# A change to a kernel

A Trainium2 kernel in Tile for eight cores. Each change is traced through the code before it is run; then its result is given, and at the end why.

## The inputs

From the reference program:

~~~python
kernel_name = 'mk_adj_preln_d1_adj_256_281715'
_drawn_inputs = setup_float32
def setup_float32(seed: int = 0):
    np.random.seed(seed)
    _w = jnp.asarray
    def _rec_inputs():
        import jax
        import jax.numpy as jnp
        _gk = jax.random.key(0)
        x = -0.0005207 + 1.001 * jax.random.normal(jax.random.fold_in(_gk, 1), (8192, 256), jnp.float32)
        _a = jax.random.bernoulli(jax.random.fold_in(_gk, 2), 0.00195312, (8192, 8192))
        _a = jnp.logical_or(_a, jnp.eye(8192, dtype=bool))
        _af = _a.astype(jnp.float32)
        adj = _af
        return x, adj
    x, adj = _rec_inputs()
    def _L0_gnn_setup():
        import jax, jax.numpy as jnp
        import numpy as np
        N = 8192
        F = 256
        NEG_INF = -9000000000000000.0
        ALPHA = 0.2
        THRESH = 1e-06
        key = jax.random.key(0)
        k1, k2, k3, k4 = jax.random.split(key, 4)
        x = jax.random.normal(k1, (N, F), jnp.float32)
        h0 = jax.random.normal(k2, (N, F), jnp.float32)
        limit = float(np.sqrt(6.0 / (2 * F + 1)) * 1.414)
        a = jax.random.uniform(k3, (2 * F, 1), jnp.float32, -limit, limit)
        temp = jnp.zeros((5,), jnp.float32)
        adj = jax.random.bernoulli(k4, 0.005, (N, N)).astype(jnp.float32)
        adj = jnp.maximum(adj, jnp.eye(N, dtype=jnp.float32))
        return {'x': x, 'h0': h0, 'a': a, 'temp': temp, 'adj': adj, 'l': 1}
    _L0_gnn_all = _L0_gnn_setup()
    _L0_gnn_in = {k: v for k, v in _L0_gnn_all.items() if k in ('h0', 'a', 'temp', )}
    del _L0_gnn_all
    return {
        "x": x,
        "adj": adj,
        "L0_gnn_h0": _L0_gnn_in["h0"],
        "L0_gnn_a": _L0_gnn_in["a"],
        "L0_gnn_temp": _L0_gnn_in["temp"],
    }
def setup_float32(seed=0):
    import zlib
    import numpy as np
    out = dict(_drawn_inputs(seed))
    spreads = {'L0_gnn_temp': (0.0, 0.8)}
    factors = {}
    for name, (base, spread) in spreads.items():
        noise = np.random.default_rng([zlib.crc32(name.encode()), seed]).standard_normal(out[name].shape)
        drawn = base * np.exp(spread * noise) if base else spread * noise
        out[name] = jnp.asarray(drawn.astype(out[name].dtype))
    for name, factor in factors.items():
        out[name] = (out[name] * factor).astype(out[name].dtype)
    return out
def setup_inputs():
    return {k: jnp.asarray(v).astype(jnp.bfloat16) for k, v in setup_float32(0).items()}
~~~

## The kernel

This version passes the check below.

~~~python
import math
import concourse.tile as tile
from concourse import bass, mybir
F32 = mybir.dt.float32
BF = mybir.dt.bfloat16
I16 = mybir.dt.int16
I32 = mybir.dt.int32
A = mybir.AluOpType
AF = mybir.ActivationFunctionType
AX = mybir.AxisListType
P = 128
F = 256
T = 8
R = 8
C = 64
HW = 258
EPS = 1e-5
THRESH = 1e-6
CLAMP = 20.0
LSC = -53.0 * math.log(2.0)
ND = 3
NSTEP = 8
def input_shard_spec():
    rows = ("core_a", "core_b", "hbm")
    return {
        "x": (rows, None),
        "adj": (rows, None),
        "L0_gnn_h0": (rows, None),
    }
def kernel(tc: tile.TileContext, ins: dict, outs: list) -> None:
    nc = tc.nc
    x, adj, h0, a_in, temp = (
        ins["x"], ins["adj"], ins["L0_gnn_h0"], ins["L0_gnn_a"], ins["L0_gnn_temp"])
    out = outs[0]
    groups = [list(range(8))]
    E = mybir.EngineType
    with tc.manual_schedule(engines={E.PE, E.Activation, E.DVE}), tc.sbuf_pool(name="wp", bufs=1) as wp, tc.sbuf_pool(name="cp", bufs=1) as cp, \
            tc.sbuf_pool(name="hp", bufs=1) as hp:
        W = [wp.tile([P, 8, T * P], BF, name=f"W{s}") for s in range(NSTEP)]
        rbc = cp.tile([P, T * P], BF, name="rbc")
        ident = cp.tile([P, P], F32, name="ident")
        identb = cp.tile([P, P], BF, name="identb")
        onec = cp.tile([P, 1], F32, name="onec")
        onesb = cp.tile([P, 32], BF, name="onesb")
        pack = cp.tile([P, 16], BF, name="pack")
        sel = cp.tile([P, 4], F32, name="sel")
        avec = cp.tile([P, C], F32, name="avec")
        bvec = cp.tile([P, C], F32, name="bvec")
        msgf = cp.tile([P, T * HW // 2], F32, name="msgf")
        coe = cp.tile([P, 8], F32, name="coe")
        kk = cp.tile([P, 8], F32, name="kk")
        inv = cp.tile([P, T], F32, name="inv")
        rs = cp.tile([P, T], F32, name="rs")
        cst = cp.tile([P, 8], F32, name="cst")
        iv2, kr = kk[:, 4:8], cst[:, 4:8]
        msg = msgf[:].bitcast(BF)
        hv = msg.rearrange("p (t d) -> p t d", d=HW)
        hallf = hp.tile([P, R, T * HW // 2], F32, name="hallf")
        hall = hallf[:].bitcast(BF)
        def hslice(c):
            return hall[:, c // T, (c % T) * HW:(c % T) * HW + 257]
        def chunk_f32(q):
            return hallf[:, 2 * q:2 * q + 2, :].rearrange("p a b -> p (a b)").rearrange("p (r f) -> p r f", r=R)
        natd_cm = tc.sbuf_pool(name="natd", bufs=5, side="right")
        natd = natd_cm.__enter__()
        with tc.sbuf_pool(name="natp", bufs=5) as natp, \
                tc.psum_pool(name="trp", bufs=2) as trp, tc.psum_pool(name="pkp", bufs=2) as pkp:
            def pkslot():
                return pkp.tile([P, P], F32, name="pk")
            nats = {}
            signed = set()
            def load(t, s):
                pool = natd if t < ND else natp
                n = pool.tile([P, 1024], BF, name="nd" if t < ND else "np")
                nc.sync.dma_start(out=n[:], in_=adj[t * P:(t + 1) * P, s * 1024:(s + 1) * 1024])
                nats[t, s] = n
            def mask(t, s, eng):
                n = nats[t, s]
                if t < ND:
                    nc.vector.tensor_scalar(n[:], n[:], 0.0, 1.9921875, op0=A.is_gt, op1=A.mult)
                elif eng == "act":
                    nc.scalar.activation(n[:], n[:].bitcast(I16), AF.Sign, bias=cst[:, 2:3])
                    signed.add((t, s))
                else:
                    nc.vector.tensor_scalar(n[:], n[:], 0.0, None, op0=A.is_gt)
            with tc.sbuf_pool(name="s0", bufs=1) as s0:
                xs = s0.tile([P, T, F], BF, name="xs")
                xv = x.rearrange("(t p) d -> p t d", p=P)
                nc.sync.dma_start(out=xs[:, 0:4, :], in_=xv[:, 0:4, :])
                nc.scalar.dma_start(out=xs[:, 4:8, :], in_=xv[:, 4:8, :])
                abc = s0.tile([P, 2 * F], BF, name="abc")
                nc.scalar.dma_start(out=abc[:], in_=a_in.rearrange("k o -> o k").partition_broadcast(P))
                tb = s0.tile([P, 5], BF, name="tb")
                nc.scalar.dma_start(out=tb[:], in_=temp.rearrange("(o k) -> o k", o=1).partition_broadcast(P))
                for t in range(ND):
                    load(t, 0)
                for t in range(2):
                    load(t, 1)
                ones = s0.tile([P, P], F32, name="ones")
                nc.gpsimd.memset(ones[:], 1.0)
                nc.gpsimd.affine_select(out=ident[:], in_=ones[:], compare_op=A.is_equal, fill=0.0,
                                        base=0, pattern=[[-1, P]], channel_multiplier=1)
                nc.gpsimd.tensor_copy(identb[:], ident[:])
                nc.gpsimd.memset(cst[:, 0:1], LSC)
                nc.gpsimd.memset(cst[:, 1:2], EPS)
                nc.gpsimd.memset(cst[:, 2:3], -0.5)
                nc.gpsimd.memset(hv[:, :, F:F + 2], 1.0)
                nc.gpsimd.memset(onec[:], 0.5 / 32.0)
                nc.gpsimd.memset(onesb[:], 1.0)
                nc.gpsimd.memset(sel[:], 0.0)
                for g in range(ND):
                    nc.gpsimd.memset(sel[32 * g:32 * g + 32, g:g + 1], 0.5 / 32.0)
                pv = s0.tile([P, 8, 16], F32, name="pv")
                pk0 = s0.tile([P, 8, 16], F32, name="pk0")
                for k in range(8):
                    nc.gpsimd.memset(pv[:, k, :], float(2 ** k))
                nc.gpsimd.affine_select(out=pk0[:], in_=pv[:], compare_op=A.is_equal, fill=0.0,
                                        base=0, pattern=[[-16, 8], [-1, 16]], channel_multiplier=1)
                st = s0.tile([P, T, 6], F32, name="st")
                mv = s0.tile([P, T, 2], F32, name="mv")
                rstd = s0.tile([P, T], F32, name="rstd")
                nb = s0.tile([P, T], F32, name="nb")
                f1 = s0.tile([P, T], F32, name="f1")
                f2own = s0.tile([P, T], F32, name="f2own")
                junk = [s0.tile([P, F], F32, name=f"junk{k}") for k in range(4)]
                def stats(hf):
                    ts = slice(4 * hf, 4 * hf + 4)
                    for t in range(4 * hf, 4 * hf + 4):
                        nc.vector.bn_stats(st[:, t, :], xs[:, t, :])
                    for t in range(4 * hf, 4 * hf + 4):
                        nc.vector.bn_aggr(mv[:, t, :], st[:, t, :])
                    nc.scalar.activation(rstd[:, ts], mv[:, ts, 1], AF.Sqrt, bias=cst[:, 1:2])
                    nc.vector.reciprocal(rstd[:, ts], rstd[:, ts])
                    nc.vector.scalar_tensor_tensor(out=nb[:, ts], in0=mv[:, ts, 0], scalar=-1.0, in1=rstd[:, ts],
                                                   op0=A.mult, op1=A.mult)
                def act_h(t):
                    nc.scalar.activation(hv[:, t, 0:F], xs[:, t, :], AF.Relu, bias=nb[:, t:t + 1], scale=rstd[:, t:t + 1])
                def dve_h(t):
                    nc.vector.tensor_scalar(hv[:, t, 0:F], xs[:, t, :], rstd[:, t:t + 1], nb[:, t:t + 1], op0=A.mult, op1=A.add)
                    nc.vector.tensor_scalar(hv[:, t, 0:F], hv[:, t, 0:F], 0.0, None, op0=A.max)
                def dot(t, dst, o):
                    nc.vector.scalar_tensor_tensor(out=junk[t % 4][:], in0=hv[:, t, 0:F], scalar=1.0, in1=abc[:, o:o + F],
                                                   op0=A.mult, op1=A.mult, accum_out=dst[:, t:t + 1])
                warm = pkslot()
                for k in range(48):
                    nc.tensor.matmul(warm[:], lhsT=ident[:], rhs=ident[:], start=True, stop=True)
                stats(0)
                for t in range(4):
                    act_h(t)
                stats(1)
                for t in (4, 5):
                    act_h(t)
                for t in range(3):
                    dot(t, f2own, F)
                for t in (6, 7):
                    dve_h(t)
                for t in (3, 6, 7, 4, 5):
                    dot(t, f2own, F)
                f2tp = pkslot()
                nc.tensor.transpose(f2tp[0:8, :], f2own[:], ident[:])
                f2t = s0.tile([8, P], F32, name="f2t")
                nc.vector.tensor_copy(f2t[:], f2tp[0:8, :])
                f2all = s0.tile([C, P], F32, name="f2all")
                with tc.collective(replica_groups=groups, shared_outs=[hallf[:], f2all[:]], sems=2) as cc:
                    i1 = cc.remote_dma_broadcast_einops(f2all[:], f2t[:], remote_sem=cc.sems[1], repeat="R t p -> S (R t) p")
                    i0 = cc.remote_dma_broadcast_einops(hallf[:], msgf[:], remote_sem=cc.sems[0], repeat="R p f -> S p R f")
                    cc.wait_inc(cc.sems[1], i1, acquire=[f2all[:]])
                    cc.wait_inc(cc.sems[0], i0, acquire=[hallf[:]])
                for t in range(T):
                    dot(t, f1, 0)
                f1c = s0.tile([P, T], F32, name="f1c")
                nc.vector.tensor_scalar(f1c[:], f1[:], 0.8, CLAMP, op0=A.mult, op1=A.min)
                nc.vector.tensor_scalar(f1c[:], f1c[:], -CLAMP, None, op0=A.max)
                for hf in range(2):
                    psf = trp.tile([P, 512], F32, name="tr")
                    for t in range(4):
                        tt = hf * 4 + t
                        nc.tensor.matmul(psf[:, t * P:(t + 1) * P], lhsT=f1c[:, tt:tt + 1].to_broadcast([P, P]), rhs=ident[:],
                                         start=True, stop=True)
                    nc.scalar.activation(rbc[:, hf * 512:(hf + 1) * 512], psf[:], AF.Exp)
                e = s0.tile([P, 5], F32, name="e")
                nc.scalar.activation(e[:], tb[:], AF.Exp, scale=-1.0)
                with nc.allow_low_precision("exact powers of two"):
                    nc.vector.tensor_reduce(out=pack[:], in_=pk0[:].rearrange("p k n -> p n k"), axis=AX.X, op=A.add)
                for t in range(ND):
                    mask(t, 0, "dve")
                f2p = pkslot()
                nc.tensor.transpose(f2p[:, 0:C], f2all[:], ident[0:C, 0:C])
                nc.scalar.activation(avec[:], f2p[:, 0:C], AF.Exp, bias=cst[:, 0:1])
                nc.scalar.activation(bvec[:], f2p[:, 0:C], AF.Exp, bias=cst[:, 0:1], scale=0.2)
                nc.vector.tensor_scalar(e[:], e[:], 1.0, None, op0=A.add)
                nc.vector.reciprocal(coe[:, 0:5], e[:])
                om = s0.tile([P, 5], F32, name="om")
                nc.vector.tensor_scalar(om[:], coe[:, 0:5], -1.0, 1.0, op0=A.mult, op1=A.add)
                nc.vector.tensor_copy(kk[:, 0:1], om[:, 2:3])
                nc.vector.tensor_tensor(kk[:, 1:2], om[:, 1:2], coe[:, 0:1], op=A.mult)
                nc.vector.tensor_tensor(kk[:, 2:3], om[:, 1:2], om[:, 0:1], op=A.mult)
                nc.vector.tensor_scalar(kk[:, 3:4], coe[:, 3:4], -1.0, None, op0=A.mult)
            with tc.sbuf_pool(name="w2p", bufs=6) as w2p, tc.sbuf_pool(name="pkip", bufs=3) as pkip, \
                    tc.sbuf_pool(name="s1b", bufs=1) as s1b, \
                    tc.psum_pool(name="accp", bufs=3) as accp, tc.psum_pool(name="sqp", bufs=1) as sqp:
                pkis = {}
                mbp_box = [None]
                def pack_piece(t, s):
                    if s == 0:
                        pkis[t] = (mbp_box[0] if t == 6 else pkip).tile([P, C, 16], I16, name="pki")
                    n = nats.pop((t, s))
                    pk = pkslot()
                    for c in range(8):
                        nc.tensor.matmul(pk[:, c * 16:(c + 1) * 16], lhsT=n[:, c * P:(c + 1) * P], rhs=pack[:],
                                         start=True, stop=True)
                    dst = pkis[t][:, s * 8:(s + 1) * 8, :]
                    src = pk[:].rearrange("p (c k) -> p c k", k=16)
                    if (t, s) in signed:
                        nc.scalar.activation(dst, src, AF.Copy, scale=0.5, bias=127.5)
                    else:
                        nc.scalar.copy(dst, src)
                def square(t, s, eng):
                    w2 = w2p.tile([P, 8, P], BF, name="w2")
                    w = W[s][:, :, t * P:(t + 1) * P]
                    if eng == "act":
                        nc.scalar.activation(w2[:], w, AF.Square)
                    else:
                        nc.gpsimd.tensor_tensor(w2[:], w, w, op=A.mult)
                    return w2
                def l1(t, s, acc):
                    for c in range(8):
                        nc.tensor.matmul(acc[:, 0:257], lhsT=W[s][:, c, t * P:(t + 1) * P], rhs=hslice(s * 8 + c),
                                         start=(s == 0 and c == 0), stop=(s == NSTEP - 1 and c == 7))
                def scaled(t, acc):
                    nc.vector.reciprocal(inv[:, t:t + 1], acc[:, 256:257])
                    tmp = w2p.tile([P, 8, P], BF, name="w2")[:].rearrange("p c i -> p (c i)").bitcast(F32)
                    nc.scalar.activation(tmp[:, 0:F], acc[:, 0:F], AF.Copy, scale=inv[:, t:t + 1])
                    return tmp
                def epilogue(t, n, ssum, tmps):
                    ts = slice(t, t + n)
                    nc.vector.tensor_tensor(iv2[:, 0:n], inv[:, ts], inv[:, ts], op=A.mult)
                    nc.vector.tensor_tensor(rs[:, ts], ssum[:, 0:n], iv2[:, 0:n], op=A.mult)
                    nc.vector.tensor_scalar(kr[:, 0:n], rs[:, ts], -1.0, kk[:, 0:1], op0=A.mult, op1=A.add)
                    for k in range(n):
                        ft, cl = tmps[k][:, 0:F], tmps[k][:, F:2 * F]
                        nc.vector.scalar_tensor_tensor(out=ft, in0=hv[:, t + k, 0:F], scalar=kr[:, k:k + 1], in1=ft,
                                                       op0=A.mult, op1=A.add)
                        nc.vector.tensor_scalar(cl, ft, THRESH, -THRESH, op0=A.min, op1=A.max)
                        nc.gpsimd.tensor_tensor(hv[:, t + k, 0:F], ft, cl, op=A.subtract)
                def sqevac(sq):
                    sqs = s1b.tile([P, 512], F32, name="sqs")
                    nc.scalar.copy(sqs[:], sq[:])
                    return sqs
                def sqsum(sqs, rhs):
                    ssum = pkslot()
                    n = rhs.shape[-1]
                    for k in range(4):
                        nc.tensor.matmul(ssum[:, 0:n], lhsT=sqs[:, k * P:(k + 1) * P], rhs=rhs, start=(k == 0), stop=(k == 3))
                    return ssum
                accs = [accp.tile([P, 512], F32, name="acc") for _ in range(ND)]
                sq = sqp.tile([P, 512], F32, name="sq")
                nc.vector.memset(sq[96:128, :], 0.0)
                def sqmm1(s, w2s):
                    for j in range(2):
                        for t in range(ND):
                            nc.tensor.matmul(sq[32 * t:32 * t + 32, :], lhsT=onesb[:], rhs=w2s[t][:, 4 * j:4 * j + 4, :],
                                             start=(s == 0 and j == 0), stop=(s == NSTEP - 1 and j == 1),
                                             tile_position=(0, 32 * t))
                nextload = [(t, s) for s in range(1, NSTEP) for t in range(ND)][2:]
                prev = None
                plist = [[(t, s) for t in (3, 4, 5)] for s in range(NSTEP)] + [[]]
                for ts in plist[0]:
                    load(*ts)
                for ts in plist[0]:
                    mask(*ts, "act")
                for s in range(NSTEP):
                    for ts in plist[s + 1]:
                        load(*ts)
                    for c in range(8):
                        cc_ = s * 8 + c
                        nc.vector.tensor_scalar(W[s][:, c, :], rbc[:], avec[:, cc_:cc_ + 1], bvec[:, cc_:cc_ + 1],
                                                op0=A.mult, op1=A.max)
                    trs = []
                    def direct(t):
                        n = nats.pop((t, s))
                        tr = trp.tile([P, 1024], BF, name="tr")
                        for c in range(8):
                            nc.tensor.transpose(tr[:, c * P:(c + 1) * P], n[:, c * P:(c + 1) * P], identb[:])
                        trs.append(tr)
                        if nextload:
                            load(*nextload.pop(0))
                    def apply(t):
                        w = W[s][:].bitcast(I32)[:, :, t * 64:(t + 1) * 64]
                        nc.vector.tensor_tensor(w, trs[t][:].bitcast(I32).rearrange("p (c i) -> p c i", i=64), w, op=A.bitwise_and)
                        if s + 1 < NSTEP:
                            mask(t, s + 1, "dve")
                    direct(0)
                    direct(1)
                    for ts in plist[s]:
                        pack_piece(*ts)
                    for ts in plist[s + 1]:
                        mask(*ts, "act")
                    if prev is not None:
                        for t in range(ND):
                            l1(t, s - 1, accs[t])
                        sqmm1(s - 1, prev)
                    apply(0)
                    direct(2)
                    apply(1)
                    apply(2)
                    prev = [square(t, s, "act" if t == 2 or (t == 1 and s == NSTEP - 1) else "pool") for t in range(ND)]
                for t in range(ND):
                    l1(t, NSTEP - 1, accs[t])
                sqmm1(NSTEP - 1, prev)
                natd_cm.__exit__(None, None, None)
                mbp_cm = tc.sbuf_pool(name="mbp", bufs=1, side="right")
                mbp = mbp_cm.__enter__()
                mbp_box[0] = mbp
                def unpack_mult(t, b):
                    if b % 2 == 0:
                        mbs[0] = mbp.tile([P, 32, P], I16, name="mb")
                        for k in range(8):
                            nc.vector.tensor_scalar(mbs[0][:, :, k * 16:(k + 1) * 16], pkis[t][:, b * 16:(b + 2) * 16, :], 1 << k, None,
                                                    op0=A.bitwise_and)
                    for g in range(2):
                        w = W[2 * b + g][:, :, t * P:(t + 1) * P]
                        o = (b % 2) * 16 + g * 8
                        nc.vector.tensor_tensor(w, mbs[0][:, o:o + 8, :], w, op=A.mult)
                mbs = [None]
                steps = [(t, b) for t in range(ND, T) for b in range(4)]
                pieces = {}
                for k in range(NSTEP):
                    pieces[k] = (6, k)
                    pieces[k + 8] = (7, k)
                w2q = {}
                accq = {}
                def produce(n):
                    t, b = steps[n]
                    unpack_mult(t, b)
                    w2q[n] = [square(t, 2 * b, "act"), square(t, 2 * b + 1, "pool" if t < T - 1 else "act")]
                def squares_mm(n):
                    t, b = steps[n]
                    if b == 0:
                        accq[t, "sq"] = sqp.tile([P, 512], F32, name="sq")
                    sqt = accq[t, "sq"]
                    w2s = w2q.pop(n)
                    for g in range(4):
                        nc.tensor.matmul(sqt[32 * g:32 * g + 32, :], lhsT=onesb[:],
                                         rhs=w2s[g // 2][:, (g % 2) * 4:(g % 2) * 4 + 4, :],
                                         start=(b == 0), stop=(b == 3), tile_position=(0, 32 * g))
                    if b == 3:
                        accq[t, "sqs"] = sqevac(sqt)
                def close_tile(t):
                    ssum = sqsum(accq[t, "sqs"], onec[:, 0:1])
                    epilogue(t, 1, ssum, [accq[t, "tmp"]])
                sqs0 = sqevac(sq)
                produce(0)
                produce(1)
                for k in range(2):
                    load(*pieces[k])
                    mask(*pieces[k], "act")
                for n, (t, b) in enumerate(steps):
                    if n + 2 in pieces:
                        load(*pieces[n + 2])
                        mask(*pieces[n + 2], "act")
                    if b == 0:
                        accq[t] = trp.tile([P, 512], F32, name="tr")
                        if t == ND:
                            tmp0 = [scaled(tt, accs[tt]) for tt in range(ND)]
                        else:
                            accq[t - 1, "tmp"] = scaled(t - 1, accq[t - 1])
                    for s in (2 * b, 2 * b + 1):
                        l1(t, s, accq[t])
                    if n > 0:
                        squares_mm(n - 1)
                    if n in pieces:
                        pack_piece(*pieces[n])
                    if n + 2 < len(steps):
                        produce(n + 2)
                    if b == 1:
                        if t == ND:
                            ssum = sqsum(sqs0, sel[:, 0:ND])
                            epilogue(0, ND, ssum, tmp0)
                        else:
                            close_tile(t - 1)
                    if t == T - 1 and b == 0:
                        with tc.collective(replica_groups=groups, shared_outs=[chunk_f32(0)], sems=1) as cc:
                            i0 = cc.remote_dma_broadcast_einops(chunk_f32(0), msgf[:, 0:HW], remote_sem=cc.sems[0],
                                                                repeat="R p f -> S p R f")
                            cc.wait_inc(cc.sems[0], i0, acquire=[chunk_f32(0)])
                accq[T - 1, "tmp"] = scaled(T - 1, accq[T - 1])
                squares_mm(len(steps) - 1)
                close_tile(T - 1)
        mbp_cm.__exit__(None, None, None)
        with tc.sbuf_pool(name="s2", bufs=1) as s2, tc.sbuf_pool(name="s2b", bufs=2) as s2b, \
                tc.sbuf_pool(name="s3", bufs=2) as s3, tc.psum_pool(name="ac2", bufs=1) as ac2:
            xo = s2.tile([P, T, F], BF, name="xo")
            nc.scalar.dma_start(out=xo[:], in_=x.rearrange("(t p) d -> p t d", p=P))
            h0s = s2.tile([P, T, F], BF, name="h0s")
            nc.scalar.dma_start(out=h0s[:], in_=h0.rearrange("(t p) d -> p t d", p=P))
            rest = hallf[:, 2:8, :]
            with tc.collective(replica_groups=groups, shared_outs=[rest], sems=3) as cc:
                incs = []
                for q in range(1, 4):
                    incs.append(cc.remote_dma_broadcast_einops(chunk_f32(q), msgf[:, q * HW:(q + 1) * HW], remote_sem=cc.sems[q - 1],
                                                               repeat="R p f -> S p R f"))
                for q in range(1, 4):
                    cc.wait_inc(cc.sems[q - 1], incs[q - 1], acquire=[chunk_f32(q)])
            outown = s2.tile([P, T, F // 2], F32, name="outown")
            gg = s2.tile([P, T], F32, name="gg")
            al = s2.tile([P, T], F32, name="al")
            nc.vector.tensor_scalar(gg[:], rs[:], coe[:, 1:2], kk[:, 1:2], op0=A.mult, op1=A.add)
            nc.vector.tensor_scalar(al[:], gg[:], kk[:, 3:4], coe[:, 1:2], op0=A.mult, op1=A.add)
            nc.vector.tensor_tensor(al[:], al[:], inv[:], op=A.mult)
            be = s2.tile([P, T, F], F32, name="be")
            def feat(c):
                r, t = c // T, c % T
                q = t // 2
                v = hall[:, 2 * q:2 * q + 2, :].rearrange("p a b -> p (a b)")
                o = (r * 2 + t % 2) * HW
                return v[:, o:o + F]
            def l2(acc, t, q, first, last):
                cs = [r * T + 2 * q + j for r in range(R) for j in range(2)]
                for n, c in enumerate(cs):
                    nc.tensor.matmul(acc[:, 0:F], lhsT=W[c // 8][:, c % 8, t * P:(t + 1) * P], rhs=feat(c),
                                     start=(first and n == 0), stop=(last and n == 15))
            def fin(acc, t):
                nc.vector.scalar_tensor_tensor(out=outown[:, t, :].bitcast(BF), in0=acc[:, 0:F], scalar=al[:, t:t + 1], in1=be[:, t, :],
                                               op0=A.mult, op1=A.add)
            def prep(t):
                nc.vector.scalar_tensor_tensor(out=be[:, t, :], in0=h0s[:, t, :], scalar=kk[:, 2:3], in1=xo[:, t, :], op0=A.mult, op1=A.add)
                nc.vector.scalar_tensor_tensor(out=be[:, t, :], in0=hv[:, t, 0:F], scalar=gg[:, t:t + 1], in1=be[:, t, :], op0=A.mult, op1=A.add)
            def send(t0, n):
                ob = s3.tile([P, R, n * F // 2], F32, name="ob")
                with tc.collective(replica_groups=groups, shared_outs=[ob[:]], sems=1) as cc:
                    i0 = cc.remote_dma_broadcast_einops(ob[:], outown[:, t0:t0 + n, :].rearrange("p t d -> p (t d)"),
                                                        remote_sem=cc.sems[0], repeat="R p f -> S p R f")
                    cc.wait_inc(cc.sems[0], i0, acquire=[ob[:]])
                ov = out.rearrange("(r t p) d -> p r t d", p=P, t=T)
                for j in range(n):
                    eng = nc.sync if (t0 + j) % 2 == 0 else nc.scalar
                    eng.dma_start(out=ov[:, :, t0 + j, :], in_=ob[:, :, j * F // 2:(j + 1) * F // 2].bitcast(BF))
            for t in range(T):
                prep(t)
            acc4 = [ac2.tile([P, 512], F32, name=f"a{t}") for t in range(4)]
            for q in range(4):
                for t in range(4):
                    l2(acc4[t], t, q, q == 0, q == 3)
            for t in range(4):
                fin(acc4[t], t)
            send(0, 2)
            send(2, 2)
            for t in range(4, T):
                acc = ac2.tile([P, 512], F32, name=f"a{t}")
                for q in range(4):
                    l2(acc, t, q, q == 0, q == 3)
                fin(acc, t)
                send(t, 1)
~~~

## The check

Each version is built for the chip and then run in the instruction-level simulator with its race detector on. The run must end, and the outputs must be finite and agree with the reference within bounds. A version can fail by a data race, a semaphore race, a deadlock, NaN or inf, wrong values, a read of memory that it has not written, or a refusal by the build. The simulator fills memory that was never written with NaN and refuses most reads of bytes that still belong to an earlier tile. Tile gives a tile its slot at its first write; tiles of one tag take their slots in the order in which the code first writes them, while other ready work may be reordered; a deadlock over slots is found when the kernel is built.

## Change 1, to the kernel above

~~~diff
--- before.py
+++ after.py
@@ -18,7 +18,7 @@
 THRESH = 1e-6
 CLAMP = 20.0
 LSC = -53.0 * math.log(2.0)
-ND = 3
+ND = 4
 NSTEP = 8
 def input_shard_spec():
     rows = ("core_a", "core_b", "hbm")
@@ -40,10 +40,8 @@
         rbc = cp.tile([P, T * P], BF, name="rbc")
         ident = cp.tile([P, P], F32, name="ident")
         identb = cp.tile([P, P], BF, name="identb")
-        onec = cp.tile([P, 1], F32, name="onec")
-        onesb = cp.tile([P, 32], BF, name="onesb")
+        halfb = cp.tile([P, 2], BF, name="halfb")
         pack = cp.tile([P, 16], BF, name="pack")
-        sel = cp.tile([P, 4], F32, name="sel")
         avec = cp.tile([P, C], F32, name="avec")
         bvec = cp.tile([P, C], F32, name="bvec")
         msgf = cp.tile([P, T * HW // 2], F32, name="msgf")
@@ -61,10 +59,10 @@
             return hall[:, c // T, (c % T) * HW:(c % T) * HW + 257]
         def chunk_f32(q):
             return hallf[:, 2 * q:2 * q + 2, :].rearrange("p a b -> p (a b)").rearrange("p (r f) -> p r f", r=R)
-        natd_cm = tc.sbuf_pool(name="natd", bufs=5, side="right")
+        natd_cm = tc.sbuf_pool(name="natd", bufs=6, side="right")
         natd = natd_cm.__enter__()
-        with tc.sbuf_pool(name="natp", bufs=5) as natp, \
-                tc.psum_pool(name="trp", bufs=2) as trp, tc.psum_pool(name="pkp", bufs=2) as pkp:
+        with tc.sbuf_pool(name="natp", bufs=4) as natp, \
+                tc.psum_pool(name="trp", bufs=3) as trp, tc.psum_pool(name="pkp", bufs=1) as pkp:
             def pkslot():
                 return pkp.tile([P, P], F32, name="pk")
             nats = {}
@@ -94,8 +92,8 @@
                 nc.scalar.dma_start(out=tb[:], in_=temp.rearrange("(o k) -> o k", o=1).partition_broadcast(P))
                 for t in range(ND):
                     load(t, 0)
-                for t in range(2):
-                    load(t, 1)
+                load(0, 1)
+                load(1, 1)
                 ones = s0.tile([P, P], F32, name="ones")
                 nc.gpsimd.memset(ones[:], 1.0)
                 nc.gpsimd.affine_select(out=ident[:], in_=ones[:], compare_op=A.is_equal, fill=0.0,
@@ -105,11 +103,7 @@
                 nc.gpsimd.memset(cst[:, 1:2], EPS)
                 nc.gpsimd.memset(cst[:, 2:3], -0.5)
                 nc.gpsimd.memset(hv[:, :, F:F + 2], 1.0)
-                nc.gpsimd.memset(onec[:], 0.5 / 32.0)
-                nc.gpsimd.memset(onesb[:], 1.0)
-                nc.gpsimd.memset(sel[:], 0.0)
-                for g in range(ND):
-                    nc.gpsimd.memset(sel[32 * g:32 * g + 32, g:g + 1], 0.5 / 32.0)
+                nc.gpsimd.memset(halfb[:], 0.5)
                 pv = s0.tile([P, 8, 16], F32, name="pv")
                 pk0 = s0.tile([P, 8, 16], F32, name="pk0")
                 for k in range(8):
@@ -142,8 +136,8 @@
                     nc.vector.scalar_tensor_tensor(out=junk[t % 4][:], in0=hv[:, t, 0:F], scalar=1.0, in1=abc[:, o:o + F],
                                                    op0=A.mult, op1=A.mult, accum_out=dst[:, t:t + 1])
                 warm = pkslot()
-                for k in range(48):
-                    nc.tensor.matmul(warm[:], lhsT=ident[:], rhs=ident[:], start=True, stop=True)
+                for k in range(60):
+                    nc.tensor.matmul(warm[:], lhsT=identb[:], rhs=identb[:], start=True, stop=True)
                 stats(0)
                 for t in range(4):
                     act_h(t)
@@ -197,13 +191,12 @@
                 nc.vector.tensor_tensor(kk[:, 2:3], om[:, 1:2], om[:, 0:1], op=A.mult)
                 nc.vector.tensor_scalar(kk[:, 3:4], coe[:, 3:4], -1.0, None, op0=A.mult)
             with tc.sbuf_pool(name="w2p", bufs=6) as w2p, tc.sbuf_pool(name="pkip", bufs=3) as pkip, \
-                    tc.sbuf_pool(name="s1b", bufs=1) as s1b, \
-                    tc.psum_pool(name="accp", bufs=3) as accp, tc.psum_pool(name="sqp", bufs=1) as sqp:
+                    tc.psum_pool(name="accp", bufs=ND) as accp:
                 pkis = {}
                 mbp_box = [None]
                 def pack_piece(t, s):
                     if s == 0:
-                        pkis[t] = (mbp_box[0] if t == 6 else pkip).tile([P, C, 16], I16, name="pki")
+                        pkis[t] = (mbp_box[0] if t == 7 else pkip).tile([P, C, 16], I16, name="pki")
                     n = nats.pop((t, s))
                     pk = pkslot()
                     for c in range(8):
@@ -229,13 +222,14 @@
                                          start=(s == 0 and c == 0), stop=(s == NSTEP - 1 and c == 7))
                 def scaled(t, acc):
                     nc.vector.reciprocal(inv[:, t:t + 1], acc[:, 256:257])
-                    tmp = w2p.tile([P, 8, P], BF, name="w2")[:].rearrange("p c i -> p (c i)").bitcast(F32)
+                    tmp = mbp_box[0].tile([P, 2 * F], F32, name="tmp", bufs=2)
                     nc.scalar.activation(tmp[:, 0:F], acc[:, 0:F], AF.Copy, scale=inv[:, t:t + 1])
                     return tmp
-                def epilogue(t, n, ssum, tmps):
+                def epilogue(t, n, sqa, tmps):
                     ts = slice(t, t + n)
                     nc.vector.tensor_tensor(iv2[:, 0:n], inv[:, ts], inv[:, ts], op=A.mult)
-                    nc.vector.tensor_tensor(rs[:, ts], ssum[:, 0:n], iv2[:, 0:n], op=A.mult)
+                    for k in range(n):
+                        nc.vector.tensor_tensor(rs[:, t + k:t + k + 1], sqa[k][:, 257:258], iv2[:, k:k + 1], op=A.mult)
                     nc.vector.tensor_scalar(kr[:, 0:n], rs[:, ts], -1.0, kk[:, 0:1], op0=A.mult, op1=A.add)
                     for k in range(n):
                         ft, cl = tmps[k][:, 0:F], tmps[k][:, F:2 * F]
@@ -243,28 +237,14 @@
                                                        op0=A.mult, op1=A.add)
                         nc.vector.tensor_scalar(cl, ft, THRESH, -THRESH, op0=A.min, op1=A.max)
                         nc.gpsimd.tensor_tensor(hv[:, t + k, 0:F], ft, cl, op=A.subtract)
-                def sqevac(sq):
-                    sqs = s1b.tile([P, 512], F32, name="sqs")
-                    nc.scalar.copy(sqs[:], sq[:])
-                    return sqs
-                def sqsum(sqs, rhs):
-                    ssum = pkslot()
-                    n = rhs.shape[-1]
-                    for k in range(4):
-                        nc.tensor.matmul(ssum[:, 0:n], lhsT=sqs[:, k * P:(k + 1) * P], rhs=rhs, start=(k == 0), stop=(k == 3))
-                    return ssum
+                def sqmm(s, w2, acc):
+                    for c in range(8):
+                        nc.tensor.matmul(acc[:, 257:258], lhsT=w2[:, c, :], rhs=halfb[:, 0:1], start=False,
+                                         stop=(s == NSTEP - 1 and c == 7), skip_group_check=True)
                 accs = [accp.tile([P, 512], F32, name="acc") for _ in range(ND)]
-                sq = sqp.tile([P, 512], F32, name="sq")
-                nc.vector.memset(sq[96:128, :], 0.0)
-                def sqmm1(s, w2s):
-                    for j in range(2):
-                        for t in range(ND):
-                            nc.tensor.matmul(sq[32 * t:32 * t + 32, :], lhsT=onesb[:], rhs=w2s[t][:, 4 * j:4 * j + 4, :],
-                                             start=(s == 0 and j == 0), stop=(s == NSTEP - 1 and j == 1),
-                                             tile_position=(0, 32 * t))
                 nextload = [(t, s) for s in range(1, NSTEP) for t in range(ND)][2:]
                 prev = None
-                plist = [[(t, s) for t in (3, 4, 5)] for s in range(NSTEP)] + [[]]
+                plist = [[(t, s) for t in (4, 5, 6)] for s in range(NSTEP)] + [[]]
                 for ts in plist[0]:
                     load(*ts)
                 for ts in plist[0]:
@@ -290,24 +270,32 @@
                         nc.vector.tensor_tensor(w, trs[t][:].bitcast(I32).rearrange("p (c i) -> p c i", i=64), w, op=A.bitwise_and)
                         if s + 1 < NSTEP:
                             mask(t, s + 1, "dve")
+                    pk_q = list(plist[s])
+                    def one_pack():
+                        if pk_q:
+                            pack_piece(*pk_q.pop(0))
                     direct(0)
                     direct(1)
-                    for ts in plist[s]:
-                        pack_piece(*ts)
+                    direct(2)
+                    one_pack()
                     for ts in plist[s + 1]:
                         mask(*ts, "act")
-                    if prev is not None:
+                    if s > 0:
+                        l1(0, s - 1, accs[0])
+                        one_pack()
+                        l1(1, s - 1, accs[1])
+                    apply(0)
+                    direct(3)
+                    one_pack()
+                    one_pack()
+                    if s > 0:
+                        for t in range(2, ND):
+                            l1(t, s - 1, accs[t])
                         for t in range(ND):
-                            l1(t, s - 1, accs[t])
-                        sqmm1(s - 1, prev)
-                    apply(0)
-                    direct(2)
-                    apply(1)
-                    apply(2)
-                    prev = [square(t, s, "act" if t == 2 or (t == 1 and s == NSTEP - 1) else "pool") for t in range(ND)]
-                for t in range(ND):
-                    l1(t, NSTEP - 1, accs[t])
-                sqmm1(NSTEP - 1, prev)
+                            sqmm(s - 1, prev[t], accs[t])
+                    for t in range(1, ND):
+                        apply(t)
+                    prev = [square(t, s, "act" if t % 2 else "pool") for t in range(ND)]
                 natd_cm.__exit__(None, None, None)
                 mbp_cm = tc.sbuf_pool(name="mbp", bufs=1, side="right")
                 mbp = mbp_cm.__enter__()
@@ -326,8 +314,7 @@
                 steps = [(t, b) for t in range(ND, T) for b in range(4)]
                 pieces = {}
                 for k in range(NSTEP):
-                    pieces[k] = (6, k)
-                    pieces[k + 8] = (7, k)
+                    pieces[k] = (7, k)
                 w2q = {}
                 accq = {}
                 def produce(n):
@@ -336,22 +323,16 @@
                     w2q[n] = [square(t, 2 * b, "act"), square(t, 2 * b + 1, "pool" if t < T - 1 else "act")]
                 def squares_mm(n):
                     t, b = steps[n]
-                    if b == 0:
-                        accq[t, "sq"] = sqp.tile([P, 512], F32, name="sq")
-                    sqt = accq[t, "sq"]
-                    w2s = w2q.pop(n)
-                    for g in range(4):
-                        nc.tensor.matmul(sqt[32 * g:32 * g + 32, :], lhsT=onesb[:],
-                                         rhs=w2s[g // 2][:, (g % 2) * 4:(g % 2) * 4 + 4, :],
-                                         start=(b == 0), stop=(b == 3), tile_position=(0, 32 * g))
-                    if b == 3:
-                        accq[t, "sqs"] = sqevac(sqt)
+                    for k, w2 in enumerate(w2q.pop(n)):
+                        sqmm(2 * b + k, w2, accq[t])
                 def close_tile(t):
-                    ssum = sqsum(accq[t, "sqs"], onec[:, 0:1])
-                    epilogue(t, 1, ssum, [accq[t, "tmp"]])
-                sqs0 = sqevac(sq)
+                    epilogue(t, 1, [accq[t]], [accq[t, "tmp"]])
                 produce(0)
+                for t in range(ND):
+                    l1(t, NSTEP - 1, accs[t])
                 produce(1)
+                for t in range(ND):
+                    sqmm(NSTEP - 1, prev[t], accs[t])
                 for k in range(2):
                     load(*pieces[k])
                     mask(*pieces[k], "act")
@@ -361,9 +342,7 @@
                         mask(*pieces[n + 2], "act")
                     if b == 0:
                         accq[t] = trp.tile([P, 512], F32, name="tr")
-                        if t == ND:
-                            tmp0 = [scaled(tt, accs[tt]) for tt in range(ND)]
-                        else:
+                        if t > ND:
                             accq[t - 1, "tmp"] = scaled(t - 1, accq[t - 1])
                     for s in (2 * b, 2 * b + 1):
                         l1(t, s, accq[t])
@@ -373,12 +352,10 @@
                         pack_piece(*pieces[n])
                     if n + 2 < len(steps):
                         produce(n + 2)
-                    if b == 1:
-                        if t == ND:
-                            ssum = sqsum(sqs0, sel[:, 0:ND])
-                            epilogue(0, ND, ssum, tmp0)
-                        else:
-                            close_tile(t - 1)
+                    if t == ND and b < 2:
+                        epilogue(2 * b, 2, accs[2 * b:2 * b + 2], [scaled(tt, accs[tt]) for tt in (2 * b, 2 * b + 1)])
+                    if t > ND and b == 1:
+                        close_tile(t - 1)
                     if t == T - 1 and b == 0:
                         with tc.collective(replica_groups=groups, shared_outs=[chunk_f32(0)], sems=1) as cc:
                             i0 = cc.remote_dma_broadcast_einops(chunk_f32(0), msgf[:, 0:HW], remote_sem=cc.sems[0],
~~~

### Trace

1. Hunks in order:
 - `ND` goes from 3 to 4, so tiles 0-3 are direct and 4-7 are packed.
 - `onec`, `onesb` and `sel` are replaced by `halfb` [P,2] BF, with its memset.
 - `natd` goes 5→6 and `natp` 5→4; `trp` goes 2→3 banks and `pkp` 2→1.
 - The preloads of (0,1) and (1,1) are spelled out. The warm-up runs 60 matmuls on `identb`.
 - `s1b` and `sqp` go, and `accp` gets ND bufs. The `pki` of tile 7 comes from `mbp`.
 - `scaled` takes `tmp` (bufs=2) from `mbp`. `epilogue` reads column 257 of each acc.
 - `sqmm` replaces `sqmm1`/`sqevac`/`sqsum`.
 - The step loop is reordered around `one_pack`. `pieces` holds only tile 7.
 - The l1/sqmm tail interleaves with `produce`. The first epilogue splits into two pairs at b=0 and b=1.

2. PSUM banks: 3 (`tr`) + 1 (`pk`) + 4 (`acc`) = 8, against 2+2+3+1 = 8 before. A `tr` of [P,1024] BF is 2048 bytes, one bank, as are `psf` and `acc` of 512 F32. The Trainium skill's PSUM page gives 8 banks of 2 KiB, so it fits.

3. SBUF bytes per partition, small tiles rounded up to 32:
 - W: 131072. hallf: 33024.
 - cp: 2048+512+256+32+32+256+256+4128+5·32 = 7680.
 - natp 8192, w2p 12288, pkip 6144. Left side: 198400.
 - Right side: natd 12288, later mbp = mb 8192 + pki 2048 + 2·2048 for `tmp` = 14336. Peak 212736.
 - The former peak was cp 7776, natp 10240, s1b 2048, right 10240: 212832. The new peak is 96 bytes smaller, and the limit is about 208 KiB. The s0 phase keeps natd+natp at 20480. Space holds.

4. New operand `halfb`: `nc.gpsimd.memset(halfb[:], 0.5)` writes it before any `sqmm`. The matmul has lhsT `w2[:, c, :]` [128 j,128 i] and rhs [128,1], giving [128,1] at byte 1028 of the bank in F32. Before, 32 identical rows were summed with weight 0.5/32, which is also 0.5. The scale therefore agrees, and row i lands on partition i, as `iv2` expects.

5. Does `start=False` on column 257 add to stale data? `l1` issues `start=(s == 0 and c == 0)` on columns 0:257. By the PSUM page that clears bits over the whole bank in the written quadrants, column 257 included, while setting only columns written. The first `sqmm` on each acc follows: in the loop at s=1, `l1(0,0)`…`l1(3,0)` precede `sqmm(0,…)` on PE. In the tail, `l1(4,0)`, `l1(4,1)` at n=0 precede `squares_mm(0)` at n=1. Matmuls start and complete in program order on TensorE. The first write overwrites, and the other 63 (8 per step, 8 steps) add. No second `start` hits the bank before its last read. The later `stop` of l1 has no effect on data; `skip_group_check=True` covers the interleaved group.

6. PSUM conflicts: `scaled(t - 1)` on ACT and DVE reads the bank at b=0, then `squares_mm(n-1)` writes column 257 from PE, then `close_tile` reads it at b=1. All name one tile object, and Tile orders same-bank accesses of two engines within a tensor. A partial-sum read of 0:257 occurs after l1's last matmul.

7. natd slots: (0..3,0),(0,1),(1,1) fill six. `nextload[2:]` starts at (2,1). At s=0, `direct(0)` loads (2,1), `direct(1)` (3,1), `direct(2)` (0,2), `direct(3)` (1,2), each into the slot its `direct` frees in order. `mask(0,2)` at s=1 finds (0,2) already queued. At s=7 `nextload` is empty: 28−2 = 26 entries, popped by s=6. The guard `if nextload` handles that.

8. natp with 4 slots: can ACT stall on a mask whose load waits for ACT? At s=0, (4,0),(5,0),(6,0),(4,1) fill it. (5,1) needs `pack(4,0)`, and (6,1) needs `pack(5,0)`.
 - ACT order: evac(4,0), masks (4,1),(5,1),(6,1), evac(5,0), evac(6,0).
 - PE order: direct 0-2, pack(4,0), direct(3), pack(5,0), pack(6,0).
 - pack(5,0) needs the one `pk` slot, freed by evac(4,0), which stands before the masks. direct(3) needs a `tr` slot, freed by `apply(0)` on DVE, whose earlier work needs no mask from ACT.
 - So (6,1) loads, the masks finish, evac(5,0) runs, and pack(6,0) follows.

9. Middle step s=3: pack(4,3), masks, `l1(0,2)`, pack(5,3), `l1(1,2)`, direct(3), pack(6,3); the fourth `one_pack` finds an empty list. (6,4) takes the slot of (5,3), packed before anything that waits for a later ACT evac. The load of (2,4) may queue behind (6,4), but is first needed by DVE after `apply(2)` of s=3, and pack(5,3) does not need that. At s=7 `plist[8]` is empty. The chain stays acyclic.

10. `tr` slots: the fourth, `direct(3)`, comes after `apply(0)` in code. The next step's direct(0), (1), (2) take slots freed by apply(1), (2), (3). In the tail `accq[4..7]` use them; `accq[7]` reuses a slot whose reader `close_tile(4)` ran at t=5, b=1.

11. w2p: each step makes 4, with 6 slots. At s=1 the third square needs `sqmm(0, prev[0])`, on PE in the same step and depending only on earlier squares. After s=7, 4 + `produce(0)` 2 = 6. `produce(1)` needs prev[0], prev[1] of s=7 freed by `sqmm(7,…)`, written later in the code. Is that a slot deadlock? PE has only `l1(t,7)` before it, which needs apply(3,7); its own queue carries nothing of `produce(1)`. ACT holds its square until then, and the squares of s=7 precede it. `produce(n+2)` afterwards follows `squares_mm(n-1)`, which frees the pair.

12. `tmp` with two slots: n=0 uses both; n=1's `scaled(2)` on ACT waits for the Pool subtract of tile 0, which waits on DVE work of n=0 already ahead. The Pool square of step 3 depends on DVE and on slots freed by `squares_mm(0)`, not on `scaled(2)`. That clears.

13. Epilogue operands: `sqa[k][:, 257:258]` is the sole PSUM tensor input, `iv2` is SBUF; legal on VectorE. `inv` for both tiles is written by `scaled` while the argument list is built. Tiles 0-3 finish by n=1, before the chunk 0 broadcast at n=12. That follows l1(7,0) and l1(7,1), the last readers of ranks 0 and 1 in `hallf[:, 0:2]`.

14. `pkis[7]` is filled at n=0..7 and first unpacked by `produce(12)` at n=10; `mbp_box[0]` is set before. `pkip`'s three slots serve 4, 5 and 6. The `bufs=2` argument of `tile` and `skip_group_check` have definitions that are not printed.

15. Nothing found fails. The riskiest new access is column 257 accumulating without a start of its own; `start=(s == 0 and c == 0)` in `l1`, always issued first in that bank, closes it. Slot waits across ACT and PE come next, closed by evac(4,s) standing ahead of the masks. The version is expected to pass.

Verdict before the run: it passes the check (chance of passing: 82 in 100).

### Result

The version passed the check.

## Why change 1 passed

A near version deadlocked:

~~~text
concourse.bass_interp.DeadlockException: Deadlock detected!
Tile w2_1989 (needed by I-1990, InstActivation from kernel.py::226) is waiting for a slot of tag 'w2' (without tag= or offset=, a tile's tag is its name) of pool 'w2p' (bufs=6); all of that tag's slots are held by w2_1851, w2_1853, w2_1929, w2_1931, w2_1980, w2_1982.
If the tiles on a line above must be live at the same time, raise bufs= for their tag or give some of them another tag.
Core 0, ins I-2007, InstMatmult from kernel.py::242 deadlocked waiting for instruction I-1990, InstActivation from kernel.py::226 to complete in instruction I-2007
[cut]
~~~

From that version to this one:

~~~diff
--- before.py
+++ after.py
@@ -62,5 +62,5 @@
         natd_cm = tc.sbuf_pool(name="natd", bufs=6, side="right")
         natd = natd_cm.__enter__()
-        with tc.sbuf_pool(name="natp", bufs=5) as natp, \
+        with tc.sbuf_pool(name="natp", bufs=4) as natp, \
                 tc.psum_pool(name="trp", bufs=3) as trp, tc.psum_pool(name="pkp", bufs=1) as pkp:
             def pkslot():
@@ -223,5 +223,5 @@
                 def scaled(t, acc):
                     nc.vector.reciprocal(inv[:, t:t + 1], acc[:, 256:257])
-                    tmp = w2p.tile([P, 8, P], BF, name="w2")[:].rearrange("p c i -> p (c i)").bitcast(F32)
+                    tmp = mbp_box[0].tile([P, 2 * F], F32, name="tmp", bufs=2)
                     nc.scalar.activation(tmp[:, 0:F], acc[:, 0:F], AF.Copy, scale=inv[:, t:t + 1])
                     return tmp
@@ -343,7 +343,5 @@
                     if b == 0:
                         accq[t] = trp.tile([P, 512], F32, name="tr")
-                        if t == ND:
-                            tmp0 = [scaled(tt, accs[tt]) for tt in range(ND)]
-                        else:
+                        if t > ND:
                             accq[t - 1, "tmp"] = scaled(t - 1, accq[t - 1])
                     for s in (2 * b, 2 * b + 1):
@@ -355,9 +353,8 @@
                     if n + 2 < len(steps):
                         produce(n + 2)
-                    if b == 1:
-                        if t == ND:
-                            epilogue(0, ND, accs, tmp0)
-                        else:
-                            close_tile(t - 1)
+                    if t == ND and b < 2:
+                        epilogue(2 * b, 2, accs[2 * b:2 * b + 2], [scaled(tt, accs[tt]) for tt in (2 * b, 2 * b + 1)])
+                    if t > ND and b == 1:
+                        close_tile(t - 1)
                     if t == T - 1 and b == 0:
                         with tc.collective(replica_groups=groups, shared_outs=[chunk_f32(0)], sems=1) as cc:
~~~

The easiest place to break is step 4 (t=5, b=0), where `accq[t - 1, "tmp"] = scaled(t - 1, accq[t - 1])` comes before `squares_mm(n - 1)`. The squares of steps 3, 4 and 5 then fill all six `w2` slots, and the next to be freed are step 3's, by `squares_mm(3)`. Its matmuls write column 257 of `accq[4]`, the bank that `scaled(4)` still has to read.

In the near version `scaled` took its `tmp` from tag `w2`. The ids fit this step: w2_1851/1853, w2_1929/1931 and w2_1980/1982 are three pairs of squares. w2_1989 is the `tmp` that I-1990 writes. After I-1990 the sixteen `l1` matmuls take 1991 to 2006, and I-2007 is the first `sqmm` matmul. I-2007 waits for I-1990, and I-1990 waits for a slot that step 3's `sqmm` matmuls must free.

The line `mbp_box[0].tile([P, 2 * F], F32, name="tmp", bufs=2)` cuts that circle. Splitting tiles 0-3 into pairs keeps two slots enough.

The deciding rule, that a slot frees only after its tile's last use, comes from the message and the code. The run was a simulator's; the chip is not run.

The trace in hindsight. The forecast was right. Step 6 set down the order that matters, `scaled` then `squares_mm` on one bank, and step 12 cleared `tmp` for steps 0 and 1. Neither joined these to the six `w2` slots at step 4, so the near version's cycle was never tested. Step 15 put the main risk on column 257.

Step 11 is false in "`produce(n+2)` afterwards follows `squares_mm(n-1)`": at n=0 `if n > 0` skips it, and `produce(2)` takes the slots of prev[2] and prev[3], freed by `sqmm(NSTEP - 1, …)`.

The byte sums recount: 212736 against about 212,800. The pass settles step 14's open doubt, `bufs=2` and `skip_group_check`, for the build and simulator.

To carry over. When a scratch tile shares a tag with queued work, count the slots held at its first write, and check whether the instruction that frees the next one must wait for the reader that fills the scratch tile. Repeat the count at each later tile change, since in the near version the first steps cleared and step 4 did not.
